# A change to a kernel

A Trainium2 kernel in Tile for eight cores. Each change is traced through the code before it is run; then its result is given, and at the end why.

## The inputs

From the reference program:

~~~python
kernel_name = 'mk_prb_d1_jaxref_r8_e9d5bd'
_drawn_inputs = setup_float32
def setup_float32(seed: int=0):
    np.random.seed(seed)
    _w = jnp.asarray
    def _L0_attn_setup():
        import jax, jax.numpy as jnp
        import numpy as np
        EMB, KDIM, B, S = (128, 64, 8, 256)
        key = jax.random.key(0)
        kx, kq, kk, kv1, kv2 = jax.random.split(key, 5)
        def xavier(k, shape):
            fan_in, fan_out = shape
            lim = (6.0 / (fan_in + fan_out)) ** 0.5
            return jax.random.uniform(k, shape, jnp.float32, -lim, lim)
        return {'x': jax.random.normal(kx, (B, S, EMB), jnp.float32), 'w_q': xavier(kq, (EMB, KDIM)), 'w_k': xavier(kk, (EMB, KDIM)), 'w_v1': xavier(kv1, (EMB, KDIM)), 'w_v2': xavier(kv2, (KDIM, EMB))}
    _L0_attn_in = _L0_attn_setup()
    def _L0_ffn_setup():
        import jax, jax.numpy as jnp
        import numpy as np
        E = 16
        H = 128
        F = 256
        TOP_K = 1
        B, S = (2, 128)
        key = jax.random.key(0)
        ks = jax.random.split(key, 7)
        s = 0.02
        return {'hidden_states': jax.random.normal(ks[0], (B, S, H), jnp.float32), 'w_router': jax.random.normal(ks[1], (E, H), jnp.float32) * s, 'gate_up_proj': jax.random.normal(ks[2], (E, H, 2 * F), jnp.float32) * s, 'down_proj': jax.random.normal(ks[3], (E, F, H), jnp.float32) * s, 'w_gate': jax.random.normal(ks[4], (F, H), jnp.float32) * s, 'w_up': jax.random.normal(ks[5], (F, H), jnp.float32) * s, 'w_down': jax.random.normal(ks[6], (H, F), jnp.float32) * s}
    _L0_ffn_in = _L0_ffn_setup()
    _d = {'L0_attn_x': _L0_attn_in['x'], 'L0_attn_w_q': _L0_attn_in['w_q'], 'L0_attn_w_k': _L0_attn_in['w_k'], 'L0_attn_w_v1': _L0_attn_in['w_v1'], 'L0_attn_w_v2': _L0_attn_in['w_v2'], 'L0_ffn_w_router': _L0_ffn_in['w_router'], 'L0_ffn_gate_up_proj': _L0_ffn_in['gate_up_proj'], 'L0_ffn_down_proj': _L0_ffn_in['down_proj'], 'L0_ffn_w_gate': _L0_ffn_in['w_gate'], 'L0_ffn_w_up': _L0_ffn_in['w_up'], 'L0_ffn_w_down': _L0_ffn_in['w_down']}
    _x0 = _d['L0_attn_x']
    _d['L0_attn_x'] = jax.random.normal(jax.random.fold_in(jax.random.key(0), 1), (4, 1024, 128), dtype=_x0.dtype)
    del _x0
    return _d
def setup_float32(seed=0):
    import zlib
    import numpy as np
    out = dict(_drawn_inputs(seed))
    spreads = {}
    factors = {'L0_ffn_w_router': 8.0,
     'L0_ffn_gate_up_proj': 8.0,
     'L0_ffn_down_proj': 8.0,
     'L0_ffn_w_gate': 6.961,
     'L0_ffn_w_up': 6.905,
     'L0_ffn_w_down': 6.879}
    for name, (base, spread) in spreads.items():
        noise = np.random.default_rng([zlib.crc32(name.encode()), seed]).standard_normal(out[name].shape)
        drawn = base * np.exp(spread * noise) if base else spread * noise
        out[name] = jnp.asarray(drawn.astype(out[name].dtype))
    for name, factor in factors.items():
        out[name] = (out[name] * factor).astype(out[name].dtype)
    return out
def setup_inputs():
    return {k: jnp.asarray(v).astype(jnp.bfloat16) for k, v in setup_float32(0).items()}
~~~

## The kernel

This version passes the check below.

~~~python
import concourse.bass as bass
import concourse.tile as tile
from concourse import mybir
from concourse.libnrt import (
    PhysicalAddress,
    get_dma_mask_from_physical,
    logical_to_physical_core_id,
)
F32 = mybir.dt.float32
BF = mybir.dt.bfloat16
I16 = mybir.dt.int16
I32 = mybir.dt.int32
ACT = mybir.ActivationFunctionType
OP = mybir.AluOpType
AX = mybir.AxisListType
NEG = -1.0e30
EPS = 1e-5
MAGIC = 12582912.0
def input_shard_spec():
    return {"L0_attn_x": (("core_a", "core_b"), None, None)}
def kernel(tc, ins, outs):
    nc = tc.nc
    x = ins["L0_attn_x"]
    out = outs[0]
    import contextlib
    with contextlib.ExitStack() as st:
        cst = st.enter_context(tc.sbuf_pool(name="cst", bufs=1))
        wk = st.enter_context(tc.sbuf_pool(name="wk", bufs=1))
        ps = st.enter_context(tc.psum_pool(name="ps", bufs=4))
        ps2 = st.enter_context(tc.psum_pool(name="ps2", bufs=2))
        st.enter_context(
            tc.manual_schedule(
                engines={
                    mybir.EngineType.PE, mybir.EngineType.Activation, mybir.EngineType.DVE,
                    mybir.EngineType.SP, mybir.EngineType.Pool,
                }
            )
        )
        uid = [0]
        def bank(dtype=F32, shape=(128, 512)):
            uid[0] += 1
            return ps.tile(list(shape), dtype, name=f"bk{uid[0]}", tag="bk")
        def warm(dst, n):
            for _ in range(n):
                nc.tensor.matmul(dst, ones[:], ones[:], start=True, stop=True)
        def pair(dtype=F32, w=512):
            uid[0] += 1
            return ps2.tile([128, 2, w], dtype, name=f"pr{uid[0]}", tag="pr")
        def sb(name, shape, dtype=BF):
            return wk.tile(list(shape), dtype, name=name)
        xa = sb("xa", [128, 4, 2, 128])
        nc.sync.dma_start(out=xa[:], in_=x[0].rearrange("(j p two) e -> p j two e", two=2, p=128))
        wr = sb("wr", [16, 128])
        nc.scalar.dma_start(out=wr[:], in_=ins["L0_ffn_w_router"][:, :])
        nc.scalar.preload_act_table_set("natural_log_exp_and_others")
        wqkv = sb("wqkv", [128, 3, 64])
        nc.sync.dma_start(out=wqkv[:, 0, :], in_=ins["L0_attn_w_q"][:, :])
        nc.sync.dma_start(out=wqkv[:, 1, :], in_=ins["L0_attn_w_k"][:, :])
        nc.sync.dma_start(out=wqkv[:, 2, :], in_=ins["L0_attn_w_v1"][:, :])
        wv2 = sb("wv2", [64, 128])
        nc.sync.dma_start(out=wv2[:], in_=ins["L0_attn_w_v2"][:, :])
        wsh = sb("wsh", [128, 6, 128])
        nc.sync.dma_start(
            out=wsh[:, 0:2, :], in_=ins["L0_ffn_w_gate"].rearrange("(p c) h -> p c h", c=2)
        )
        nc.sync.dma_start(
            out=wsh[:, 2:4, :], in_=ins["L0_ffn_w_up"].rearrange("(p c) h -> p c h", c=2)
        )
        wdn = sb("wdn", [128, 256])
        nc.sync.dma_start(out=wdn[:], in_=ins["L0_ffn_w_down"][:, :])
        W = sb("W", [128, 16, 768])
        nc.sync.dma_start(
            out=W[:, :, 0:512], in_=ins["L0_ffn_gate_up_proj"].rearrange("e h f -> h e f")
        )
        nc.sync.dma_start(
            out=W[:, :, 512:768].rearrange("p e (c h) -> p e c h", c=2),
            in_=ins["L0_ffn_down_proj"].rearrange("e (p c) h -> p e c h", c=2),
        )
        gat = [wk.tile([128, 4, 2, 128], BF, name=f"gat{j}") for j in range(4)]
        for j in range(4):
            nc.vector.memset(gat[j][:], 0.0)
        hv = nc.vector.partition_id() % 2
        ha = nc.scalar.partition_id() % 2
        hp = nc.gpsimd.partition_id() % 2
        def mk(name, shape, dtype, fill):
            t = cst.tile(list(shape), dtype, name=name)
            nc.gpsimd.memset(t[:], fill)
            return t
        ones = mk("ones", [128, 128], BF, 1.0)
        idb = cst.tile([128, 128], BF, name="idb")
        nc.gpsimd.affine_select(idb[:], ones[:], [[-1, 128]], OP.is_equal, 0.0, base=0, channel_multiplier=1)
        cen = cst.tile([128, 128], BF, name="cen")
        nc.gpsimd.memset(cen[:], -1.0 / 128)
        nc.gpsimd.affine_select(cen[:], cen[:], [[-1, 128]], OP.not_equal, 127.0 / 128, base=0, channel_multiplier=1)
        eps = mk("eps", [128, 1], F32, EPS)
        one1 = mk("one1", [128, 1], F32, 1.0)
        rst = mk("rst", [128, 4, 16], F32, 1.0)
        nc.gpsimd.memset(rst[:, :, 0:1], 0.0)
        lt = cst.tile([128, 128], BF, name="lt")
        nc.gpsimd.affine_select(lt[:], ones[:], [[1, 128]], OP.is_gt, 0.0, base=0, channel_multiplier=-1)
        base8 = cst.tile([128, 4, 16], BF, name="base8")
        nc.gpsimd.iota(base8[:], [[0, 4], [8, 16]], base=0, channel_multiplier=0, allow_small_or_imprecise_dtypes=True)
        npc = cst.tile([128, 1], F32, name="npc")
        nc.gpsimd.iota(npc[0:64, :], [[0, 1]], base=0, channel_multiplier=-1, allow_small_or_imprecise_dtypes=True)
        nc.gpsimd.iota(npc[64:128, :], [[0, 1]], base=-1024, channel_multiplier=-1, allow_small_or_imprecise_dtypes=True)
        zer = mk("zer", [128, 128], BF, 0.0)
        mm = cst.tile([128, 2, 128], BF, name="mm")
        nc.gpsimd.affine_select(mm[:, 0, :], zer[:], [[-1, 128]], OP.is_gt, NEG, base=0, channel_multiplier=1)
        nc.gpsimd.affine_select(mm[:, 1, :], zer[:], [[-1, 128]], OP.is_ge, NEG, base=0, channel_multiplier=1)
        mo = cst.tile([128, 128], BF, name="mo")
        nc.gpsimd.tensor_copy(mo[:], mm[:, bass.ds(hp, 1), :].rearrange("p o k -> p (o k)"))
        iot = cst.tile([128, 16, 64], I16, name="iot")
        nc.gpsimd.iota(iot[:], [[1024, 16], [1, 64]], base=0, channel_multiplier=0)
        vv = cst.tile([128, 8, 128], BF, name="vv")
        onesf = mk("onesf", [128, 128], F32, 1.0)
        idf = cst.tile([128, 128], F32, name="idf")
        nc.gpsimd.affine_select(idf[:], onesf[:], [[-1, 128]], OP.is_equal, 0.0, base=0, channel_multiplier=1)
        io2 = cst.tile([128, 896], I16, name="io2")
        nc.gpsimd.iota(io2[:], [[1, 896]], base=0, channel_multiplier=0)
        npo = cst.tile([128, 7], F32, name="npo")
        nc.gpsimd.iota(npo[:], [[-128, 7]], base=0, channel_multiplier=-1, allow_small_or_imprecise_dtypes=True)
        av = pair()
        wm = av[:, 1, 0:128]
        warm(wm, 15)
        t_wr = bank(BF, (128, 1024))
        nc.tensor.transpose(t_wr[:, 0:16], wr[:], idb[0:16, 0:16])
        xo = sb("xo", [128, 4, 128])
        xt = sb("xt", [128, 4, 128])
        nc.vector.tensor_copy(xo[:], xa[:, :, bass.ds(hv, 1), :].rearrange("p j o e -> p j (o e)"))
        nc.scalar.copy(xt[:], xa[:, :, bass.ds(1 - ha, 1), :].rearrange("p j o e -> p j (o e)"))
        srcs = (xo, xt)
        def two(name, shape, dtype=F32):
            return [sb(f"{name}{u}", shape, dtype) for u in range(2)]
        bs, dd, d2, m2, sv, var, lnv, rs, nmr = (
            two(n, [128, 4, 6] if n == "bs" else [128, 4])
            for n in ("bs", "dd", "d2", "m2", "sv", "var", "lnv", "rs", "nmr")
        )
        xs = two("xs", [128, 4, 128], BF)
        xn = xs[0]
        xnT = two("xnT", [128, 4, 128], BF)
        def bn(u, j):
            nc.vector.bn_stats(bs[u][:, j, :], srcs[u][:, j, :])
        def stat(u, k):
            b = bs[u]
            if k == 0:
                nc.vector.tensor_sub(dd[u][:], b[:, :, 1], b[:, :, 4])
                nc.vector.tensor_add(sv[u][:], b[:, :, 2], b[:, :, 5])
            elif k == 1:
                nc.vector.scalar_tensor_tensor(d2[u][:], dd[u][:], 0.25, dd[u][:], OP.mult, OP.mult)
            elif k == 2:
                nc.vector.scalar_tensor_tensor(var[u][:], sv[u][:], 1.0 / 128, d2[u][:], OP.mult, OP.add)
                if u == 0:
                    nc.vector.tensor_add(m2[u][:], b[:, :, 1], b[:, :, 4])
            else:
                nc.vector.scalar_tensor_tensor(nmr[u][:], m2[u][:], -0.5, rs[u][:], OP.mult, OP.mult)
        def rsq(u):
            nc.scalar.activation(lnv[u][:], var[u][:], ACT.Ln, bias=eps[:])
            nc.scalar.activation(rs[u][:], lnv[u][:], ACT.Exp, scale=-0.5)
        def scaled(j):
            nc.vector.tensor_scalar(xs[1][:, j, :], xt[:, j, :], rs[1][:, j : j + 1], None, OP.mult)
        def norm(eng, u, j):
            eng.tensor_scalar(
                xs[u][:, j, :], srcs[u][:, j, :], rs[u][:, j : j + 1], nmr[u][:, j : j + 1], OP.mult, OP.add
            )
        def transp(u):
            t_n = bank(BF, (128, 1024))
            for j in (0, 3, 2, 1):
                nc.tensor.transpose(t_n[:, j * 128 : (j + 1) * 128], xs[u][:, j, :], idb[:])
                if u == 0:
                    warm(wm, 3)
            nc.scalar.copy(xnT[u][:], t_n[:, 0:512].rearrange("p (a b) -> p a b", a=4))
        bn(0, 0)
        bn(0, 1)
        wr0 = sb("wr0", [128, 16])
        nc.vector.tensor_copy(wr0[:], t_wr[:, 0:16])
        t_x = bank(BF, (128, 1024))
        for j in range(4):
            nc.tensor.transpose(t_x[:, j * 128 : (j + 1) * 128], xo[:, j, :], idb[:])
        xrT = sb("xrT", [128, 512])
        nc.scalar.copy(xrT[:], t_x[:, 0:512])
        wcp = bank()
        nc.tensor.matmul(wcp[:, 0:16], cen[:], wr0[:], start=True, stop=True)
        wrT = sb("wrT", [128, 32])
        warm(wm, 2)
        bn(0, 2)
        bn(0, 3)
        nc.vector.tensor_copy(wrT[:, 0:16], wcp[:, 0:16])
        stat(0, 0)
        nc.vector.tensor_sub(wrT[:, 16:32], wcp[:, 0:16], wrT[:, 0:16])
        stat(0, 1)
        bn(1, 0)
        stat(0, 2)
        rsq(0)
        t_qkv = bank()
        for i in range(3):
            nc.tensor.matmul(
                t_qkv[0:64, i * 128 : (i + 1) * 128], wqkv[:, i, :], (cen if i else idb)[:], start=True, stop=True
            )
        wT = sb("wT", [64, 3, 128])
        nc.scalar.copy(wT[:], t_qkv[0:64, 0:384].rearrange("p (a b) -> p a b", a=3))
        for j in (1, 2, 3):
            bn(1, j)
        stat(0, 3)
        lg = bank()
        for j in range(4):
            for i in range(2):
                nc.tensor.matmul(
                    lg[:, j * 16 : j * 16 + 16], xrT[:, j * 128 : (j + 1) * 128], wrT[:, 16 * i : 16 * i + 16],
                    start=(i == 0), stop=(i == 1),
                )
        l = lg[:, 0:64].rearrange("p (j e) -> p j e", j=4)
        warm(wm, 2)
        t_s = pair(BF, 1024)
        for i in range(4):
            nc.tensor.transpose(t_s[:, 0, i * 128 : (i + 1) * 128], wsh[:, i, :], idb[:])
        wdv = wdn[:].rearrange("p (f c) -> p c f", c=2)
        for c in range(2):
            nc.tensor.transpose(t_s[:, 1, c * 128 : (c + 1) * 128], wdv[:, c, :], idb[:])
        warm(wm, 2)
        nc.tensor.matmul(av[:, 0, 0:128], wT[:, 0, :], wT[:, 1, :], start=True, stop=True)
        nc.tensor.matmul(av[:, 0, 128:256], wT[:, 2, :], wv2[:], start=True, stop=True)
        A = sb("A", [128, 128])
        av2 = bank()
        wm = av2[:, 0:128]
        Wv = sb("Wv", [128, 128])
        for j in (3, 2):
            nc.scalar.activation(
                xs[0][:, j, :], xo[:, j, :], ACT.Identity, bias=nmr[0][:, j : j + 1], scale=rs[0][:, j : j + 1]
            )
        stat(1, 0)
        norm(nc.vector, 0, 0)
        stat(1, 1)
        norm(nc.vector, 0, 1)
        stat(1, 2)
        nc.scalar.activation(lnv[1][:], var[1][:], ACT.Ln, bias=eps[:])
        nc.scalar.mul(A[:], av[:, 0, 0:128], 0.125)
        nc.scalar.activation(rs[1][:], lnv[1][:], ACT.Exp, scale=-0.5)
        nc.scalar.copy(Wv[:], av[:, 0, 128:256])
        mx = sb("mx", [128, 4], F32)
        nc.vector.reduce_max(mx[:], l, axis=AX.X)
        xoT = xnT[0][:].rearrange("p a b -> p (a b)")
        oh0 = sb("oh0", [128, 4, 16], F32)
        cum = sb("cum", [128, 64], F32)
        oh = sb("oh", [128, 4, 16], BF)
        sg = sb("sg", [128, 4], F32)
        sc = sb("sc", [128, 4], F32)
        nc.vector.tensor_tensor(oh0[:], l, mx[:].unsqueeze(2).broadcast_to([128, 4, 16]), OP.is_ge)
        nc.vector.tensor_mul(sg[:], mx[:], rs[0][:])
        transp(0)
        nc.scalar.activation(sg[:], sg[:], ACT.Exp, scale=-1.0)
        wshT = sb("wshT", [128, 4, 128])
        nc.scalar.copy(wshT[:], t_s[:, 0, 0:512].rearrange("p (a b) -> p a b", a=4))
        warm(wm, 8)
        scaled(0)
        scaled(1)
        nc.vector.tensor_tensor_scan(
            cum[:], rst[:].rearrange("p j e -> p (j e)"), oh0[:].rearrange("p j e -> p (j e)"), 0.0, OP.mult, OP.add
        )
        scaled(2)
        scaled(3)
        ohf = oh[:].rearrange("p j e -> p (j e)")
        nc.vector.scalar_tensor_tensor(
            ohf, cum[:], 1.0, oh0[:].rearrange("p j e -> p (j e)"), OP.is_equal, OP.mult
        )
        nc.vector.tensor_scalar(sg[:], sg[:], 1.0, None, OP.add)
        nc.vector.reciprocal(sc[:], sg[:])
        qp = bank()
        nc.tensor.matmul(qp[:], A[:], xoT, start=True, stop=True)
        qA = sb("qA", [128, 512])
        t_n1 = bank(BF, (128, 1024))
        for j in range(4):
            nc.tensor.transpose(t_n1[:, j * 128 : (j + 1) * 128], xs[1][:, j, :], idb[:])
        for lo in (0, 256):
            nc.scalar.copy(qA[:, lo : lo + 256], qp[:, lo : lo + 256])
            nc.scalar.copy(
                xnT[1][:, lo // 128 : lo // 128 + 2, :],
                t_n1[:, lo : lo + 256].rearrange("p (a b) -> p a b", a=2),
            )
        wdT = sb("wdT", [128, 2, 128])
        nc.scalar.copy(wdT[:], t_s[:, 1, 0:256].rearrange("p (a b) -> p a b", a=2))
        rk = bank()
        b8f = base8[:].rearrange("p j e -> p (j e)")
        nc.tensor.matmul(rk[:, 0:64], ones[:], b8f, start=True, stop=False)
        nc.tensor.matmul(rk[:, 0:64], lt[:], ohf, start=False, stop=False)
        for s_ in (1, 2, 3):
            nc.tensor.matmul(rk[:, 16 * s_ : 64], ones[:], ohf[:, 0 : 64 - 16 * s_], start=False, stop=False)
        for j in range(4):
            nc.tensor.matmul(rk[:, 64:80], ones[:], ohf[:, 16 * j : 16 * j + 16], start=False, stop=(j == 3))
        cmx = sb("cmx", [1, 1], I32)
        cnt = sb("cnt", [128, 16], F32)
        t4 = sb("t4", [128, 4, 16], F32)
        pos = sb("pos", [128, 4], F32)
        phl = sb("phl", [128, 2, 4])
        nc.vector.tensor_mul(t4[:], rk[:, 0:64].rearrange("p (j e) -> p j e", j=4), oh[:])
        nc.vector.reduce_sum(pos[:], t4[:], axis=AX.X)
        nc.scalar.copy(cnt[:], rk[:, 64:80])
        masks = (mm[:, 1, :], mo[:])
        nm = [sb(f"nm{j}", [128, 1], F32) for j in range(4)]
        rsum = [sb(f"rsum{j}", [128, 1], F32) for j in range(4)]
        ri = [sb(f"ri{j}", [128, 1], F32) for j in range(4)]
        Dr = [sb(f"Dr{j}", [128, 128]) for j in range(4)]
        Pq = [sb(f"Pq{j}", [128, 2, 128 * (j + 1)]) for j in range(4)]
        PA = [sb(f"PA{j}", [128, 2, 128 * (j + 1)]) for j in range(4)]
        P = [sb(f"P{j}", [128, 1024]) for j in range(4)]
        iof = iot[:].rearrange("p e s -> p (e s)")
        def mkP(eng, j):
            eng.tensor_scalar(P[j][:], iof, pos[:, j : j + 1], sc[:, j : j + 1], OP.is_equal, OP.mult)
        def values(u):
            vp = bank()
            for i in range(4):
                nc.tensor.matmul(vp[:, i * 128 : (i + 1) * 128], xnT[u][:, i, :], Wv[:], start=True, stop=True)
            return vp
        def values_out(u, vp):
            nc.scalar.copy(vv[:, 4 * u : 4 * u + 4, :], vp[:].rearrange("p (a b) -> p a b", a=4))
        def in_pair():
            t = pair()
            return [t[:, 0, :], t[:, 1, :]]
        def score(j):
            n = 128 * (j + 1)
            one = j < 2
            sp = bank()[:, 0 : 2 * n].rearrange("p (u n) -> p u n", u=2) if one else pair()[:, :, 0:n]
            for u in range(2):
                nc.tensor.matmul(
                    sp[:, u, 0:n], qA[:, j * 128 : (j + 1) * 128],
                    xnT[u][:, 0 : j + 1, :].rearrange("p a b -> p (a b)"),
                    start=(u == 0 or not one), stop=False,
                )
                nc.tensor.matmul(
                    sp[:, u, n - 128 : n], idb[:], masks[u], start=False, stop=(u == 1 or not one)
                )
            return sp
        def row_max(j, sp):
            nc.vector.reduce_max(nm[j][:], sp, axis=AX.XY, negate=True)
        def prob(j, sp):
            nc.scalar.activation(Pq[j][:], sp, ACT.Exp, bias=nm[j][:], accum_out=rsum[j][:])
        def inv(j):
            nc.vector.reciprocal(ri[j][:], rsum[j][:])
            nc.gpsimd.tensor_scalar(Dr[j][:], idb[:], ri[j][:], None, OP.mult)
        def turn(j, dst):
            for u in range(2):
                for i in range(j + 1):
                    nc.tensor.matmul(
                        dst[:, u, i * 128 : (i + 1) * 128], Pq[j][:, u, i * 128 : (i + 1) * 128], Dr[j][:],
                        start=True, stop=True,
                    )
        def attend(j):
            for i in range(j + 1):
                for u in range(2):
                    nc.tensor.matmul(
                        acc[j], PA[j][:, u, i * 128 : (i + 1) * 128], vv[:, 4 * u + i, :], start=False, stop=False
                    )
        def shared(c, b_):
            for q in range(2):
                nc.tensor.matmul(b_[q], wshT[:, 2 * q + c, :], xoT, start=True, stop=True)
        sh = sb("sh", [128, 2, 512])
        sp0 = pair()
        shared(0, [sp0[:, 0, :], sp0[:, 1, :]])
        nc.scalar.copy(sh[:], sp0[:])
        nc.gpsimd.tensor_copy(phl[:, 0, :], pos[:])
        nc.gpsimd.tensor_sub(phl[:, 1, :], pos[:], phl[:, 0, :])
        mkP(nc.gpsimd, 3)
        mkP(nc.vector, 0)
        s0 = score(0)
        row_max(0, s0)
        prob(0, s0)
        nc.vector.reduce_max(cmx[:], rk[0:1, 64:80], axis=AX.X)
        s1 = score(1)
        row_max(1, s1)
        vp = values(0)
        values_out(0, vp)
        prob(1, s1)
        s2 = score(2)
        row_max(2, s2)
        s3 = score(3)
        row_max(3, s3)
        HOT = [mybir.EngineType.PE, mybir.EngineType.Activation, mybir.EngineType.Pool]
        cv = nc.values_load(
            cmx[0:1, 0:1], engines=HOT, min_val=0, max_val=512,
            skip_runtime_bounds_check_because="a count of at most 512 tokens",
        )
        with tc.If(cv > 64, preferred_fallthrough_block=False):
            G = nc.gpsimd
            tA = sb("tA", [128, 16], F32)
            o128 = sb("o128", [128, 16], F32)
            exc = sb("exc", [128, 17], F32)
            ex2 = sb("ex2", [128, 16], F32)
            be = sb("be", [128, 16], F32)
            Do = sb("Do", [128, 16], F32)
            xof = sb("xof", [128, 4, 128], F32)
            G.tensor_copy(xof[:], xo[:])
            G.memset(exc[:], 0.0)
            G.tensor_scalar(tA[:], cnt[:], 1.0 / 128, -65.0 / 128 - 0.49609375, OP.mult, OP.add)
            G.tensor_scalar(tA[:], tA[:], 0.0, MAGIC, OP.max, OP.add)
            G.tensor_scalar(tA[:], tA[:], MAGIC - 1.0, None, OP.subtract)
            G.tensor_scalar(o128[:], cnt[:], 64.5, 128.0, OP.is_ge, OP.mult)
            G.tensor_mul(o128[:], o128[:], tA[:])
            a, b = o128, ex2
            for d in (1, 2, 4, 8):
                G.tensor_copy(b[:, 0:d], a[:, 0:d])
                G.tensor_add(b[:, d:16], a[:, d:16], a[:, 0 : 16 - d])
                a, b = b, a
            G.tensor_copy(exc[:, 1:17], a[:])
            G.tensor_scalar(be[:], base8[:, 0, :], 128.0, None, OP.mult)
            G.tensor_sub(Do[:], exc[:, 0:16], be[:])
            t5 = sb("t5", [128, 4, 16], F32)
            t6 = sb("t6", [128, 4, 8], F32)
            sD = sb("sD", [128, 4], F32)
            sE = sb("sE", [128, 4], F32)
            po = sb("po", [128, 4], F32)
            mpo = sb("mpo", [128, 4], F32)
            msc = sb("msc", [128, 4], F32)
            def sum16(dst, src):
                G.tensor_add(t6[:], src[:, :, 0:8], src[:, :, 8:16])
                G.tensor_add(t6[:, :, 0:4], t6[:, :, 0:4], t6[:, :, 4:8])
                G.tensor_add(t6[:, :, 0:2], t6[:, :, 0:2], t6[:, :, 2:4])
                G.tensor_add(dst.unsqueeze(2), t6[:, :, 0:1], t6[:, :, 1:2])
            G.tensor_mul(t5[:], oh[:], be[:].unsqueeze(1).broadcast_to([128, 4, 16]))
            sum16(sE[:], t5)
            G.tensor_sub(sE[:], pos[:], sE[:])
            G.tensor_scalar(sE[:], sE[:], 63.5, None, OP.is_ge)
            G.tensor_mul(t5[:], oh[:], Do[:].unsqueeze(1).broadcast_to([128, 4, 16]))
            sum16(sD[:], t5)
            G.tensor_add(po[:], pos[:], sD[:])
            G.tensor_scalar(po[:], po[:], 63.0, None, OP.subtract)
            G.tensor_mul(po[:], po[:], sE[:])
            G.tensor_scalar(po[:], po[:], 1.0, None, OP.subtract)
            G.tensor_scalar(mpo[:], po[:], -1.0, None, OP.mult)
            so_ = sb("so_", [128, 4], F32)
            G.tensor_mul(so_[:], mx[:], rs[0][:])
            nc.scalar.activation(so_[:], so_[:], ACT.Exp, scale=-1.0)
            nc.scalar.activation(so_[:], so_[:], ACT.Ln, bias=one1[:])
            nc.scalar.activation(so_[:], so_[:], ACT.Exp, scale=-1.0)
            G.tensor_scalar(msc[:], so_[:], -1.0, None, OP.mult)
            lt16 = sb("lt16", [1, 7, 16], F32)
            eki = sb("eki", [1, 8], I32)
            for k in range(7):
                G.tensor_scalar(lt16[:, k, :], exc[0:1, 1:17], 128.0 * k, None, OP.is_le)
            for d in (8, 4, 2, 1):
                G.tensor_add(lt16[:, :, 0:d], lt16[:, :, 0:d], lt16[:, :, d : 2 * d])
            G.tensor_scalar(eki[:, 0:7].unsqueeze(2), lt16[:, :, 0:1], 15.0, None, OP.min)
            G.tensor_copy(eki[:, 7:8], exc[0:1, 16:17])
            pr = bank()
            for j in range(4):
                nc.tensor.matmul(
                    pr[:, j * 128 : (j + 1) * 128], po[:, j : j + 1].broadcast_to([128, 128]), idf[:],
                    start=True, stop=True,
                )
            pro = sb("pro", [128, 512], F32)
            nc.scalar.copy(pro[:], pr[:])
            def blocks(k0, k1):
                n = k1 - k0
                ab = sb(f"ab{k0}", [128, 896])
                Po = [sb(f"Po{k0}{j}", [128, 128 * n]) for j in range(4)]
                for j in range(4):
                    nc.scalar.activation(
                        ab[:, 0 : 128 * n], io2[:, 128 * k0 : 128 * k1], ACT.Abs, bias=mpo[:, j : j + 1]
                    )
                    nc.scalar.activation(
                        Po[j][:], ab[:, 0 : 128 * n], ACT.Relu, bias=so_[:, j : j + 1], scale=msc[:, j : j + 1]
                    )
                PTo = sb(f"PTo{k0}", [128, n, 512])
                for k in range(n):
                    nc.scalar.activation(ab[:, 0:512], pro[:], ACT.Abs, bias=npo[:, k0 + k : k0 + k + 1])
                    nc.scalar.activation(PTo[:, k, :], ab[:, 0:512], ACT.Relu, bias=one1[:], scale=-1.0)
                xgo = sb(f"xgo{k0}", [128, 128 * n])
                for lo in range(0, 128 * n, 512):
                    hi = min(lo + 512, 128 * n)
                    gp = bank()
                    for j in range(4):
                        nc.tensor.matmul(
                            gp[:, 0 : hi - lo], xn[:, j, :], Po[j][:, lo:hi], start=(j == 0), stop=(j == 3)
                        )
                    nc.scalar.copy(xgo[:, lo:hi], gp[:, 0 : hi - lo])
                yo = sb(f"yo{k0}", [128, n, 128])
                ho = sb(f"ho{k0}", [128, n, 2, 128])
                so = sb(f"so{k0}", [128, n, 2, 128], F32)
                uo = sb(f"uo{k0}", [128, n, 2, 128], F32)
                for k in range(n):
                    rv = nc.tensor.value_load(eki[0:1, k0 + k : k0 + k + 1], min_val=0, max_val=15)
                    we = W[:, bass.ds(rv, 1), :].rearrange("p o f -> p (o f)")
                    gu = bank()
                    for c in range(2):
                        for q in range(2):
                            nc.tensor.matmul(
                                gu[:, (2 * q + c) * 128 : (2 * q + c + 1) * 128],
                                we[:, 256 * q + c : 256 * q + 256 : 2],
                                xgo[:, 128 * k : 128 * k + 128], start=True, stop=True,
                            )
                    gu4 = gu[:].rearrange("p (q c s) -> p q c s", q=2, c=2)
                    nc.scalar.activation(so[:, k], gu4[:, 0], ACT.Silu)
                    nc.scalar.copy(uo[:, k], gu4[:, 1])
                    G.tensor_mul(ho[:, k], so[:, k], uo[:, k])
                    yk = bank()
                    for c in range(2):
                        nc.tensor.matmul(
                            yk[:, 0:128], ho[:, k, c, :], we[:, 512 + 128 * c : 640 + 128 * c],
                            start=(c == 0), stop=(c == 1),
                        )
                    nc.scalar.copy(yo[:, k, :], yk[:, 0:128])
                ad = sb(f"ad{k0}", [128, 4, 128], F32)
                for j in range(4):
                    ao = bank()
                    for k in range(n):
                        nc.tensor.matmul(
                            ao[:, 0:128], PTo[:, k, j * 128 : (j + 1) * 128], yo[:, k, :],
                            start=(k == 0), stop=(k == n - 1),
                        )
                    nc.scalar.copy(ad[:, j, :], ao[:, 0:128])
                G.tensor_add(xof[:], xof[:], ad[:])
                G.tensor_copy(xo[:], xof[:])
            nc.scalar.preload_act_table_set("silu_and_others")
            blocks(0, 2)
            nb = nc.values_load(eki[0:1, 7:8], engines=HOT, min_val=0, max_val=896)
            with tc.If(nb > 256):
                blocks(2, 7)
            nc.scalar.preload_act_table_set("natural_log_exp_and_others")
        xg = sb("xg", [128, 1024])
        def gather(h_, j):
            nc.tensor.matmul(
                gp[h_][:], xn[:, j, :], P[j][:, 512 * h_ : 512 * h_ + 512], start=(j == 0), stop=(j == 2)
            )
        pr = bank()
        for j in range(4):
            for q in range(2):
                nc.tensor.matmul(
                    pr[:, j * 128 : (j + 1) * 128], phl[:, q, j : j + 1].broadcast_to([128, 128]), idb[:],
                    start=(q == 0), stop=(q == 1),
                )
        prob(2, s2)
        prob(3, s3)
        nc.scalar.preload_act_table_set("silu_and_others")
        mkP(nc.vector, 1)
        mkP(nc.vector, 2)
        for j in range(3):
            inv(j)
        gp = [bank(), bank()]
        gather(0, 0)
        gather(1, 0)
        v1 = values(1)
        for h_, j in ((0, 1), (0, 3), (0, 2), (1, 1), (1, 3), (1, 2)):
            gather(h_, j)
        prs = sb("prs", [128, 512], I16)
        PT = sb("PT", [128, 8, 512])
        def mkPT(eng, g):
            eng.tensor_scalar(PT[:, g, :], prs[:], 2048.0 * g, None, OP.is_equal)
        nc.vector.tensor_copy(xg[:, 0:512], gp[0][:])
        inv(3)
        nc.vector.tensor_scalar(prs[:], pr[:], npc[:], None, OP.add)
        nc.vector.tensor_copy(xg[:, 512:1024], gp[1][:])
        for g in (4, 5, 6, 7):
            mkPT(nc.gpsimd, g)
        hsh = sb("hsh", [128, 2, 512])
        hA = sb("hA", [128, 2, 2, 512])
        sst = sb("sst", [128, 2, 512])
        def gate_up(h_, c, gu):
            for q in range(2):
                for e in range(8 * h_, 8 * h_ + 8):
                    nc.tensor.matmul(
                        gu[q][:, 64 * (e % 8) : 64 * (e % 8) + 64], W[:, e, 256 * q + c : 256 * q + 256 : 2],
                        xg[:, 64 * e : 64 * e + 64], start=True, stop=True,
                    )
            tmp = sb(f"ast{h_}{c}", [128, 512])
            nc.scalar.activation(tmp[:], gu[0], ACT.Silu)
            return tmp, gu[1]
        def glu(h_, c, t):
            nc.vector.tensor_mul(hA[:, c, h_, :], t[0][:], t[1])
        def shared_glu(c, t):
            nc.scalar.activation(sst[:, c, :], t[0], ACT.Silu)
            nc.vector.tensor_mul(hsh[:, c, :], sst[:, c, :], t[1])
        def turn_out(j, t):
            nc.scalar.copy(PA[j][:], t)
        g00 = gate_up(0, 0, in_pair())
        glu(0, 0, g00)
        g01 = gate_up(0, 1, in_pair())
        glu(0, 1, g01)
        g10 = gate_up(1, 0, [bank()[:], bank()[:]])
        values_out(1, v1)
        t0 = bank()[:, 0:256].rearrange("p (u n) -> p u n", u=2)
        ya = bank()
        turn(0, t0)
        g11 = gate_up(1, 1, in_pair())
        glu(1, 0, g10)
        mkPT(nc.vector, 0)
        glu(1, 1, g11)
        sh1 = in_pair()
        shared(1, sh1)
        nc.scalar.activation(sst[:, 0, :], sh[:, 0, :], ACT.Silu)
        nc.scalar.activation(sst[:, 1, :], sh1[0], ACT.Silu)
        turn_out(0, t0)
        nc.vector.tensor_mul(hsh[:, 0, :], sst[:, 0, :], sh[:, 1, :])
        nc.vector.tensor_mul(hsh[:, 1, :], sst[:, 1, :], sh1[1])
        for g in range(1, 4):
            mkPT(nc.vector, g)
        fin = [sb(f"fin{j}", [128, 128]) for j in range(4)]
        y = sb("y", [128, 8, 128])
        def expert_down(g0, g1, ya):
            for g in range(g0, g1):
                for c in range(2):
                    for i in range(2):
                        e = 2 * g + i
                        nc.tensor.matmul(
                            ya[64 * i : 64 * i + 64, (g - g0) * 128 : (g - g0 + 1) * 128],
                            hA[:, c, e // 8, 64 * (e % 8) : 64 * (e % 8) + 64],
                            W[:, e, 512 + 128 * c : 640 + 128 * c],
                            start=(c == 0), stop=(c == 1),
                        )
        acc = []
        def base(j, c):
            nc.tensor.matmul(
                acc[j], hsh[:, c, j * 128 : (j + 1) * 128], wdT[:, c, :], start=(c == 0), stop=False
            )
        def combine(j, lo, hi):
            for g in range(lo, hi):
                nc.tensor.matmul(
                    acc[j], PT[:, g, j * 128 : (j + 1) * 128], y[:, g, :], start=False, stop=(g == 7)
                )
        expert_down(0, 4, ya)
        nc.scalar.copy(y[:, 0:4, :], ya[:].rearrange("p (a b) -> p a b", b=128))
        t1 = bank()[:].rearrange("p (u n) -> p u n", u=2)
        turn(1, t1)
        yb = pair()[:, 0, :]
        expert_down(4, 8, yb)
        for j in range(2):
            acc.append(bank()[:, 0:128])
            base(j, 0)
        t2 = pair()[:, :, 0:384]
        turn(2, t2)
        nc.scalar.copy(y[:, 4:8, :], yb.rearrange("p (a b) -> p a b", b=128))
        turn_out(1, t1)
        turn_out(2, t2)
        t3 = pair()
        for j in range(4):
            if j > 1:
                acc.append(bank()[:, 0:128])
                base(j, 0)
            base(j, 1)
            combine(j, 0, 4)
            if j == 0:
                turn(3, t3)
                turn_out(3, t3[:])
            attend(j)
            combine(j, 4, 8)
            nc.vector.tensor_add(fin[j][:], acc[j], xo[:, j, :])
        with tc.collective(replica_groups=[list(range(8))], shared_outs=[g_[:] for g_ in gat], sems=4) as cc:
            recv = cc.sems
            for arm in tc.SwitchCoreId([mybir.EngineType.Pool]):
                lg_ = arm.logical
                rank = lg_ % 8
                base = lg_ - rank
                n4 = arm.node_id_4
                pt = logical_to_physical_core_id(base, n4, trn_type="TRN2")
                def mask_to0(r):
                    src = logical_to_physical_core_id(base + r, n4, trn_type="TRN2")
                    return get_dma_mask_from_physical(src, pt)
                tgt = PhysicalAddress.from_phys(pt)
                m = mask_to0(rank)
                for j in range(4):
                    cc.remote_dma(
                        gat[j][:, rank // 2, rank % 2, :], fin[j][:],
                        remote_sem=recv[j], pid=tgt.pnc, routing_id=tgt.rid, dma_engine_mask=m,
                    )
                if rank == 0:
                    tot = sum(bin(mask_to0(r)).count("1") for r in range(8))
                    for j in range(4):
                        cc.wait_inc(recv[j], tot, acquire=[gat[j][:]])
        ov = out.rearrange("b (j p two) e -> p b j (two e)", two=2, p=128)
        for j in range(4):
            (nc.sync if j % 2 == 0 else nc.scalar).dma_start(
                out=ov[:, :, j], in_=gat[j][:].rearrange("p b t e -> p b (t e)")
            )
~~~

## The check

Each version is built for the chip and then run in the instruction-level simulator with its race detector on. The run must end, and the outputs must be finite and agree with the reference within bounds. A version can fail by a data race, a semaphore race, a deadlock, NaN or inf, wrong values, a read of memory that it has not written, or a refusal by the build. The simulator fills memory that was never written with NaN and refuses most reads of bytes that still belong to an earlier tile. Tile gives a tile its slot at its first write; tiles of one tag take their slots in the order in which the code first writes them, while other ready work may be reordered; a deadlock over slots is found when the kernel is built.

## Change 1, to the kernel above

~~~diff
--- before.py
+++ after.py
@@ -92,7 +92,6 @@
         cen = cst.tile([128, 128], BF, name="cen")
         nc.gpsimd.memset(cen[:], -1.0 / 128)
         nc.gpsimd.affine_select(cen[:], cen[:], [[-1, 128]], OP.not_equal, 127.0 / 128, base=0, channel_multiplier=1)
-        eps = mk("eps", [128, 1], F32, EPS)
         one1 = mk("one1", [128, 1], F32, 1.0)
         rst = mk("rst", [128, 4, 16], F32, 1.0)
         nc.gpsimd.memset(rst[:, :, 0:1], 0.0)
@@ -109,16 +108,7 @@
         nc.gpsimd.affine_select(mm[:, 1, :], zer[:], [[-1, 128]], OP.is_ge, NEG, base=0, channel_multiplier=1)
         mo = cst.tile([128, 128], BF, name="mo")
         nc.gpsimd.tensor_copy(mo[:], mm[:, bass.ds(hp, 1), :].rearrange("p o k -> p (o k)"))
-        iot = cst.tile([128, 16, 64], I16, name="iot")
-        nc.gpsimd.iota(iot[:], [[1024, 16], [1, 64]], base=0, channel_multiplier=0)
         vv = cst.tile([128, 8, 128], BF, name="vv")
-        onesf = mk("onesf", [128, 128], F32, 1.0)
-        idf = cst.tile([128, 128], F32, name="idf")
-        nc.gpsimd.affine_select(idf[:], onesf[:], [[-1, 128]], OP.is_equal, 0.0, base=0, channel_multiplier=1)
-        io2 = cst.tile([128, 896], I16, name="io2")
-        nc.gpsimd.iota(io2[:], [[1, 896]], base=0, channel_multiplier=0)
-        npo = cst.tile([128, 7], F32, name="npo")
-        nc.gpsimd.iota(npo[:], [[-128, 7]], base=0, channel_multiplier=-1, allow_small_or_imprecise_dtypes=True)
         av = pair()
         wm = av[:, 1, 0:128]
         warm(wm, 15)
@@ -154,8 +144,7 @@
             else:
                 nc.vector.scalar_tensor_tensor(nmr[u][:], m2[u][:], -0.5, rs[u][:], OP.mult, OP.mult)
         def rsq(u):
-            nc.scalar.activation(lnv[u][:], var[u][:], ACT.Ln, bias=eps[:])
-            nc.scalar.activation(rs[u][:], lnv[u][:], ACT.Exp, scale=-0.5)
+            nc.gpsimd.tensor_scalar(rs[u][:], var[u][:], EPS, -0.5, OP.add, OP.pow)
         def scaled(j):
             nc.vector.tensor_scalar(xs[1][:, j, :], xt[:, j, :], rs[1][:, j : j + 1], None, OP.mult)
         def norm(eng, u, j):
@@ -164,10 +153,10 @@
             )
         def transp(u):
             t_n = bank(BF, (128, 1024))
-            for j in (0, 3, 2, 1):
+            for j in (0, 3, 1, 2) if u == 0 else range(4):
                 nc.tensor.transpose(t_n[:, j * 128 : (j + 1) * 128], xs[u][:, j, :], idb[:])
                 if u == 0:
-                    warm(wm, 3)
+                    warm(wm, 1)
             nc.scalar.copy(xnT[u][:], t_n[:, 0:512].rearrange("p (a b) -> p a b", a=4))
         bn(0, 0)
         bn(0, 1)
@@ -184,13 +173,16 @@
         warm(wm, 2)
         bn(0, 2)
         bn(0, 3)
+        stat(0, 0)
         nc.vector.tensor_copy(wrT[:, 0:16], wcp[:, 0:16])
-        stat(0, 0)
+        stat(0, 1)
         nc.vector.tensor_sub(wrT[:, 16:32], wcp[:, 0:16], wrT[:, 0:16])
-        stat(0, 1)
-        bn(1, 0)
         stat(0, 2)
         rsq(0)
+        iot = cst.tile([128, 16, 64], I16, name="iot")
+        nc.gpsimd.iota(iot[:], [[1024, 16], [1, 64]], base=0, channel_multiplier=0)
+        bn(1, 0)
+        bn(1, 1)
         t_qkv = bank()
         for i in range(3):
             nc.tensor.matmul(
@@ -198,9 +190,15 @@
             )
         wT = sb("wT", [64, 3, 128])
         nc.scalar.copy(wT[:], t_qkv[0:64, 0:384].rearrange("p (a b) -> p a b", a=3))
-        for j in (1, 2, 3):
-            bn(1, j)
         stat(0, 3)
+        for j in (3, 2):
+            nc.scalar.activation(
+                xs[0][:, j, :], xo[:, j, :], ACT.Identity, bias=nmr[0][:, j : j + 1], scale=rs[0][:, j : j + 1]
+            )
+        bn(1, 2)
+        norm(nc.vector, 0, 0)
+        norm(nc.vector, 0, 1)
+        bn(1, 3)
         lg = bank()
         for j in range(4):
             for i in range(2):
@@ -209,35 +207,34 @@
                     start=(i == 0), stop=(i == 1),
                 )
         l = lg[:, 0:64].rearrange("p (j e) -> p j e", j=4)
-        warm(wm, 2)
         t_s = pair(BF, 1024)
         for i in range(4):
             nc.tensor.transpose(t_s[:, 0, i * 128 : (i + 1) * 128], wsh[:, i, :], idb[:])
+        warm(wm, 1)
+        nc.tensor.matmul(av[:, 0, 0:128], wT[:, 0, :], wT[:, 1, :], start=True, stop=True)
+        nc.tensor.matmul(av[:, 0, 128:256], wT[:, 2, :], wv2[:], start=True, stop=True)
         wdv = wdn[:].rearrange("p (f c) -> p c f", c=2)
         for c in range(2):
             nc.tensor.transpose(t_s[:, 1, c * 128 : (c + 1) * 128], wdv[:, c, :], idb[:])
-        warm(wm, 2)
-        nc.tensor.matmul(av[:, 0, 0:128], wT[:, 0, :], wT[:, 1, :], start=True, stop=True)
-        nc.tensor.matmul(av[:, 0, 128:256], wT[:, 2, :], wv2[:], start=True, stop=True)
         A = sb("A", [128, 128])
         av2 = bank()
         wm = av2[:, 0:128]
         Wv = sb("Wv", [128, 128])
-        for j in (3, 2):
-            nc.scalar.activation(
-                xs[0][:, j, :], xo[:, j, :], ACT.Identity, bias=nmr[0][:, j : j + 1], scale=rs[0][:, j : j + 1]
-            )
         stat(1, 0)
-        norm(nc.vector, 0, 0)
-        stat(1, 1)
-        norm(nc.vector, 0, 1)
-        stat(1, 2)
-        nc.scalar.activation(lnv[1][:], var[1][:], ACT.Ln, bias=eps[:])
-        nc.scalar.mul(A[:], av[:, 0, 0:128], 0.125)
-        nc.scalar.activation(rs[1][:], lnv[1][:], ACT.Exp, scale=-0.5)
-        nc.scalar.copy(Wv[:], av[:, 0, 128:256])
         mx = sb("mx", [128, 4], F32)
         nc.vector.reduce_max(mx[:], l, axis=AX.X)
+        stat(1, 1)
+        stat(1, 2)
+        rsq(1)
+        onesf = mk("onesf", [128, 128], F32, 1.0)
+        idf = cst.tile([128, 128], F32, name="idf")
+        nc.gpsimd.affine_select(idf[:], onesf[:], [[-1, 128]], OP.is_equal, 0.0, base=0, channel_multiplier=1)
+        io2 = cst.tile([128, 896], I16, name="io2")
+        nc.gpsimd.iota(io2[:], [[1, 896]], base=0, channel_multiplier=0)
+        npo = cst.tile([128, 7], F32, name="npo")
+        nc.gpsimd.iota(npo[:], [[-128, 7]], base=0, channel_multiplier=-1, allow_small_or_imprecise_dtypes=True)
+        nc.scalar.mul(A[:], av[:, 0, 0:128], 0.125)
+        nc.scalar.copy(Wv[:], av[:, 0, 128:256])
         xoT = xnT[0][:].rearrange("p a b -> p (a b)")
         oh0 = sb("oh0", [128, 4, 16], F32)
         cum = sb("cum", [128, 64], F32)
@@ -251,17 +248,16 @@
         wshT = sb("wshT", [128, 4, 128])
         nc.scalar.copy(wshT[:], t_s[:, 0, 0:512].rearrange("p (a b) -> p a b", a=4))
         warm(wm, 8)
-        scaled(0)
-        scaled(1)
         nc.vector.tensor_tensor_scan(
             cum[:], rst[:].rearrange("p j e -> p (j e)"), oh0[:].rearrange("p j e -> p (j e)"), 0.0, OP.mult, OP.add
         )
-        scaled(2)
-        scaled(3)
+        scaled(0)
         ohf = oh[:].rearrange("p j e -> p (j e)")
         nc.vector.scalar_tensor_tensor(
             ohf, cum[:], 1.0, oh0[:].rearrange("p j e -> p (j e)"), OP.is_equal, OP.mult
         )
+        for j in (1, 2, 3):
+            scaled(j)
         nc.vector.tensor_scalar(sg[:], sg[:], 1.0, None, OP.add)
         nc.vector.reciprocal(sc[:], sg[:])
         qp = bank()
~~~

### Trace

1. The hunks in order.
   - `eps` [128,1] goes.
   - `iot`, `onesf`, `idf`, `io2`, `npo` leave the early Pool constants.
   - `rsq` becomes one Pool `tensor_scalar` with add and pow, writing `rs[u]` from `var[u]`. `lnv` is no longer written.
   - `transp(0)` visits j = 0, 3, 1, 2 with one warm matmul each.
   - `stat(0, 0)` and `stat(0, 1)` move around the `wrT` writes. `iot` is rebuilt after `rsq(0)`. The `bn(1, j)` calls spread out.
   - The ScalarE `xs[0]` writes (j = 3, 2) and the VectorE `norm` calls move ahead of `lg`.
   - On PE, the `av[:, 0]` matmuls move before the `wdv` transposes, and warm counts drop.
   - `stat(1, *)` interleaves with `reduce_max(mx)`. `rsq(1)` replaces Ln/Exp. The `idf` group is rebuilt there.
   - The `scaled` calls move around the scan and the `oh` write.

2. Does any reader of `eps` remain? It had two: the old `rsq` and the separate `lnv[1]` activation. Both are deleted. The overflow branch uses `one1`, which is still made early. No name is left undefined.

3. The moved constants need a writer before their first read. `iot` is first read by `iof = iot[:]...` and `mkP(nc.gpsimd, 3)`, long after its new place. `idf` is read in the `tc.If` block as a matmul operand, and its source `onesf` is made two lines before it. `io2` and `npo` are read only in `blocks`. All are written on Pool ahead of the branch and unconditionally, under the same names and shapes. `cst` has bufs=1 and the names are distinct, so no slot is shared. Space shrinks by `eps` alone.

4. `lnv[0]` and `lnv[1]` are created but never written. Could an unwritten tile be refused? A slot comes at the first write. The earlier version also created `m2[1]` and `nmr[1]`, and neither was written: `if u == 0` guards `m2`, and `stat(1, 3)` is never called. Two more of the same kind add no new case, and nothing reads `lnv`.

5. Legality of `nc.gpsimd.tensor_scalar(rs[u][:], var[u][:], EPS, -0.5, OP.add, OP.pow)`. Both tensors are [128,4] F32 in SBUF, so the Trainium skill's ban on GpSimd touching PSUM is not met. The two immediates follow the form of `G.tensor_scalar(tA[:], ..., OP.mult, OP.add)`. The new element is `OP.pow` on Pool, and the Trainium skill does not say whether Pool accepts it. This stays the one open point. The printed lines show nothing against it.

6. Value of that line: (var + 1e-5)^(-0.5). The old pair gave exp(-0.5·ln(var + 1e-5)), the same quantity. `var` is sv/128 plus 0.25·dd², which is non-negative, so the base is at least 1e-5 and no NaN arises. The result is F32, and the difference is far below bf16 rounding. The routing one-hot comes from `l` and `mx` without `rs`, so token choice cannot flip.

7. Dataflow for u = 0. `bn(0, 0..3)` precedes `stat(0, 0)`, which reads all four columns. `stat(0, 1)` reads `dd`. `stat(0, 2)` reads `sv` and `d2`, and writes `var` and `m2`. Then come `rsq(0)` and `stat(0, 3)`, which reads `m2` and `rs`. The ScalarE j = 3, 2 writes and `norm` j = 0, 1 follow. All four `xs[0]` columns have a writer before `transp(0)`. The edges Pool to VectorE and VectorE to ScalarE are tile accesses, which get semaphores.

8. Dataflow for u = 1. `bn(1, 0)`, `bn(1, 1)`, `bn(1, 2)` and `bn(1, 3)` all come before `stat(1, 0)`. `stat(1, 1)` and `stat(1, 2)` follow, then `rsq(1)`, and `scaled(0..3)` comes after. Each column is written once, and `t_n1` transposes them later. `bn(1, j)` reads `xt`, copied by ScalarE near the start. Nothing is missing.

9. `wrT`: columns 0:16 are copied from `wcp`, and the residual then reads `wcp` and `wrT[:, 0:16]`. Only `stat(0, 1)` stands between. That subtraction has one PSUM input, which is allowed.

10. Could the in-order queues form a cycle? ScalarE now waits at `xs[0]` j = 3 for `nmr[0]`, behind the `wT` copy. `nmr[0]` needs VectorE up to `stat(0, 3)`. That needs `wcp` (PE, before `t_qkv`), `xt` (ScalarE, earlier) and `rs[0]` (Pool). Pool's `rsq(0)` sits behind constants and the `mo` copy only, none waiting on VectorE or ScalarE. PE `lg` needs `xrT` (ScalarE, before `wT`) and `wrT` (VectorE, before `stat(0, 2)`). VectorE `reduce_max(mx)` waits for `lg`, and PE reaches `lg` without `rs[1]`. Pool then waits for `var[1]`, behind `mx`, and this too flows forward. ScalarE copies of `av` wait for PE matmuls that need `wT`, already copied. No loop appears.

11. PSUM slots. "bk" first writes: `t_wr`, `t_x`, `wcp`, `t_qkv` fill four. `lg` reuses `t_wr` (reader `wr0`, done earlier). `t_n` reuses `t_x` (reader `xrT`). `av2` is first written by the warm after the first transpose and takes `wcp` (last reader: the `wrT` residual). `qp` takes `t_qkv` (reader `wT`). `t_n1` takes `lg` (last readers: `mx` and `oh0`). The order is as before, and every release is upstream.

12. "pr" slots: `av`, `t_s`, then `sp0` in `av`'s slot. The last uses of `av` are the A and Wv copies, both before `sp0`. `wm` is still `av[:, 1, 0:128]` at the new `warm(wm, 1)`, because rebinding to `av2` comes afterwards. A pair holds two 2 KiB banks, so warm and `av[:, 0]` use different banks. The two `av[:, 0]` matmuls are complete single groups on disjoint columns, so clearing bits in the bank loses no data. The `wdv` transposes fill bank 1 of `t_s`, read later by the `wdT` copy.

13. `transp(0)` with order 0, 3, 1, 2 still covers columns 0..511 before the 512-column copy. The `else range(4)` arm is never called.

14. Scan order: `cum` reads `rst` and `oh0`, both written, and `oh` reads `cum`. `scaled(0)` between them writes only `xs[1]`. Operands start at partition 0, so no inputs in different quadrants arise on VectorE.

15. Activation tables: Exp, Identity and copies run under the preloaded set. The branch's Ln is unchanged, and it reloads the set after Silu.

16. Weighing: every moved read keeps its writer ahead of it, slots release in order and the arithmetic matches. The riskiest new access is the Pool pow line. Its value and ordering are closed by `stat(0, 2)`/`stat(1, 2)` before each `rsq`. Only the build's acceptance of pow on Pool remains, as a possible H. The forecast is a pass.

Verdict before the run: it passes the check (chance of passing: 87 in 100).

### Result

The version was refused by the build.

~~~text
AssertionError: tensor_scalar on nc.gpsimd: op0=add and op1=pow must each be one of bypass, add, subtract, mult, max, min, is_equal, is_gt, is_ge, is_le, is_lt, the Pool engine's TENSOR_SCALAR op set (neuron-cc: NCC_IXCG966 "Instruction engine check failed (Pool)"; a bit-vector op pair is a Vector-engine-only form there, NCC_IBIR766). not_equal and the bit-vector ops run on nc.vector.tensor_scalar; divide, pow, mod and abs_max on neither engine's tensor_scalar
~~~

## Trying a fix

The build refuses a tensor_scalar on nc.gpsimd with op0=add and op1=pow. That is the new line of rsq, `nc.gpsimd.tensor_scalar(rs[u][:], var[u][:], EPS, -0.5, OP.add, OP.pow)`, the only printed use of pow, first reached at `rsq(0)`; `rsq(1)` would emit it again. The message puts pow on neither engine's tensor_scalar, so moving the line to nc.vector would be refused too. Step 5 left this acceptance open. A repair has to form (var + EPS)^(-0.5) for both u by an accepted route. ScalarE's Ln with bias `eps`, then Exp with scale -0.5, does so in the already preloaded set, and `lnv` still exists. The change also deleted `eps`, which must be made again before `rsq(0)`. Correcting the helper mends both calls and leaves every reordering in place.

~~~diff
--- before.py
+++ after.py
@@ -93,4 +93,5 @@
         nc.gpsimd.memset(cen[:], -1.0 / 128)
         nc.gpsimd.affine_select(cen[:], cen[:], [[-1, 128]], OP.not_equal, 127.0 / 128, base=0, channel_multiplier=1)
+        eps = mk("eps", [128, 1], F32, EPS)
         one1 = mk("one1", [128, 1], F32, 1.0)
         rst = mk("rst", [128, 4, 16], F32, 1.0)
@@ -145,5 +146,6 @@
                 nc.vector.scalar_tensor_tensor(nmr[u][:], m2[u][:], -0.5, rs[u][:], OP.mult, OP.mult)
         def rsq(u):
-            nc.gpsimd.tensor_scalar(rs[u][:], var[u][:], EPS, -0.5, OP.add, OP.pow)
+            nc.scalar.activation(lnv[u][:], var[u][:], ACT.Ln, bias=eps[:])
+            nc.scalar.activation(rs[u][:], lnv[u][:], ACT.Exp, scale=-0.5)
         def scaled(j):
             nc.vector.tensor_scalar(xs[1][:, j, :], xt[:, j, :], rs[1][:, j : j + 1], None, OP.mult)
~~~

No pow remains, and both activations are forms that passed before. ScalarE reaches `rsq(0)` after the `xrT` copy and waits only for `var[0]`. At `rsq(1)` it waits for `var[1]`, behind `reduce_max(mx)` and so behind `lg`, whose inputs `xrT` and `wrT` need nothing later on ScalarE. The `wT` copy precedes it, so no cycle forms. The `eps` tile restores the earlier space total. A hidden fault in the moved lines is the remaining small risk. Chance of passing: 92 in 100.

The patched version passed the check.

The run confirms that the build accepts the patched version and that it passes the simulator's check; it was not run on a chip. The patch cures the fault. It gives up computing `rs` on Pool in one instruction and keeps the moved lines, none tested alone. The forecast says of `rsq(0)` that ScalarE "waits only for `var[0]`"; it also reads `eps`, which Pool writes.

## Why change 1 failed

The rule comes from the message: the build checks each op of a Pool `tensor_scalar` on its own against a fixed set of eleven, so one accepted op does not carry the other. Before the change, ScalarE's `ACT.Ln` and `ACT.Exp` formed the same power as activation functions, and no `tensor_scalar` had to supply it.

On a chip. The build refuses this version, so no program exists and nothing reaches a chip.

The trace in hindsight. Step 5 went wrong. It asked whether the operands and ops were legal, supported the two immediates with `G.tensor_scalar(tA[:], ..., OP.mult, OP.add)`, and left `OP.pow` with "The printed lines show nothing against it." That treated a missing objection as support. The printed code gave a warning: the Pool `tensor_scalar` calls use only mult, add, max, subtract, is_ge, is_le, is_equal and min, and no instruction in the passing kernel uses `OP.pow`. None of this states the op set, which only the message prints, so it supported doubt rather than proof. Step 16 then named the right line as the one possible H but weighed it lightly.

The failing version was never simulated. The patched version passed with the moved lines in place, but with `rs` formed on ScalarE, so it says nothing of the queue order that steps 7 and 10 traced through a Pool `rsq`.

To carry over. When a change gives an engine an ALU op that no instruction of that form in the passing kernel uses, check the op itself against that engine's set for that instruction form. Legal operands and immediates do not show that the op is accepted.
